# A change to a kernel

A Trainium2 kernel in raw Bass. Each change is traced through the code before it is run; then its result is given, and at the end why.

## The inputs

From the reference program:

~~~python
kernel_name = 'mk_adj_preln_d1_adj_r2_6f2ef9'
~~~

The reference program's inputs, by name, type and shape:

~~~text
x: float32 [16, 512, 384]
adj: float32 [16, 512, 512]
L0_gnn_Wl: float32 [2, 384, 384]
L0_gnn_bl: float32 [2, 384]
L0_gnn_Ws: float32 [2, 384, 384]
L0_gnn_bs: float32 [2, 384]
L0_gnn_Wr: float32 [2, 384, 384]
L0_gnn_br: float32 [2, 384]
L0_gnn_ln_w: float32 [2, 384]
L0_gnn_ln_b: float32 [2, 384]
~~~

## The kernel

This version passes the check below. Parts that the changes do not touch are left out, as marked.

~~~python
from contextlib import ExitStack
import concourse.bass as bass
from concourse import mybir
F32 = mybir.dt.float32
F32R = mybir.dt.float32r
ALU = mybir.AluOpType
ACT = mybir.ActivationFunctionType
P = 128
def build_digcn(nc, x, adj_t, w_t, bl, bs, br, ln_w, ln_b, ln_w0_t, ln_b0_t, out):
    n_graphs, n_rows, dim = x.shape
    layers = w_t.shape[0]
    pairs = n_graphs // 2
    assert pairs > 2
    TILES = n_rows // P
    KB = dim // P
    EXT = dim + 2
    LINE = 64
    HW_ROW = -(-EXT * 4 // LINE) * (LINE // 4)
    scale = 1.0 / float(dim) ** 0.5
    STEPS = 2 * layers
    assert (TILES, layers) == (4, 2)
    PROJ = [(t, n) for t in range(TILES) for n in range(2)]
    SELF = [(t, 2) for t in range(TILES)]
    TURN = [("T", db) for db in range(KB)]
    UNITS_0 = [("P", *p) for p in PROJ + SELF] + TURN
    UNITS_1 = [("P", *p) for p in PROJ[:4]] + [("M",)] + [("P", *p) for p in PROJ[4:] + SELF] + TURN
    ORDERS = [UNITS_0, UNITS_0, UNITS_1, UNITS_1]
    P_ORDER = PROJ + SELF
    ROT = 4
    ALL_UNITS = [(s, u) for s in range(STEPS) for u in ORDERS[s]]
    U_FROM = [0, 1, 2, 2]
    off_at = [0, 3 * P]
    EIGHT = (8, 8, 8, 8)
    FOUR = (4, 4, 4, 4)
    THREE = (3, 3, 3, 3)
    TWO = (2, 2, 2, 2)
    ONE = (1, 1, 1, 1)
    N_P = (12, 12, 12, 12)
    N_E = (0, 0, 4, 4)
    N_M = (0, 0, 1, 1)
    N_Z = (4, 4, 0, 0)
    N_HT = (0, 3, 3, 0)
    N_SHIFT = (1, 1, 0, 0)
    N_DG = (8, 8, 8, 8)
    LEAD_T = KB
    ctx = ExitStack()
    with ctx:
        def sb(name, shape, dt=F32):
            return ctx.enter_context(nc.sbuf_tensor(name, shape, dt))
        def sem(name):
            return ctx.enter_context(nc.semaphore(name))
        w_hi = sb("w_hi", [P, layers, KB, 3 * dim], F32R)
        w_lo = sb("w_lo", [P, layers, KB, 3 * dim], F32R)
        ht_hi = sb("ht_hi", [P, 2, KB, n_rows], F32R)
        ht_lo = sb("ht_lo", [P, 2, KB, n_rows], F32R)
        et_hi = sb("et_hi", [P, TILES, n_rows], F32R)
        et_lo = sb("et_lo", [P, TILES, n_rows], F32R)
        hw_hi = sb("hw_hi", [P, TILES, 2, HW_ROW], F32R)
        hw_lo = sb("hw_lo", [P, TILES, 2, dim], F32R)
        dg = sb("dg", [P, 2, 2, 2, P], F32R)
        e_sb = sb("e_sb", [P, TILES, n_rows])
        adj_sb = [sb(f"adj_{g}", [P, TILES, n_rows]) for g in "ab"]
        x_sb = [sb(f"x_{g}", [P, TILES, dim]) for g in "ab"]
        x_norm = sb("x_norm", [P, TILES, dim])
        z = sb("z", [P, TILES, dim])
        proj = sb("proj", [P, 2, 2, dim])
        u_off = sb("u_off", [P, 5 * P])
        w_stage = sb("w_stage", [P, 3 * dim])
        bias = sb("bias", [P, layers, 3, dim])
        gamma = sb("gamma", [P, dim])
        beta = sb("beta", [P, dim])
        ident = sb("ident", [P, P])
        tri = sb("tri", [P, 2, P])
        diag_junk = sb("diag_junk", [P, TILES, P])
        hs = sb("hs", [P, TILES, EXT])
        minus_half = sb("minus_half", [P, TILES])
        gamma_t = sb("gamma_t", [P, KB])
        beta_t = sb("beta_t", [P, KB])
        neg_max = sb("neg_max", [P, TILES])
        z_sum = sb("z_sum", [P, 2, TILES])
        e_diag = sb("e_diag", [P, TILES])
        den = sb("den", [P, TILES])
        den_eps = sb("den_eps", [P, TILES])
        stats = sb("stats", [P, TILES, 6])
# ... lines 85 to 93 left out
        u_ps = [ctx.enter_context(nc.psum_tensor(f"u_ps{t}", [P, n_rows], F32)) for t in range(TILES)]
        rot_ps = [ctx.enter_context(nc.psum_tensor(f"rot_ps{t}", [P, n_rows], F32)) for t in range(ROT)]
        m_rows = u_off[:, 0:n_rows]
        ht_f32 = x_norm[:, :, :].rearrange("p t n -> p (t n)").rearrange("p (k n) -> p k n", n=n_rows)
        u_raw = sem("u_raw")
        u_full = sem("u_full")
        off_copied = sem("off_copied")
        max_done = sem("max_done")
        exp_done = sem("exp_done")
        masked = sem("masked")
        diag_done = sem("diag_done")
        et_hi_done = sem("et_hi_done")
        et_lo_done = sem("et_lo_done")
        dg_done = sem("dg_done")
        p_ready = sem("p_ready")
# ... lines 109 to 148 left out
        w_lo1_done = sem("w_lo1_done")
        out_stored = sem("out_stored")
        consts = sem("consts")
        zeros_done = sem("zeros_done")
        XS = 2 * TILES + 1
        X_ACT = 2
        def at(it, s, count, per):
            return it * sum(per) + (sum(per[:s]) + count)
        def place(it, s, unit):
            return it * len(ALL_UNITS) + sum(len(ORDERS[r]) for r in range(s)) + ORDERS[s].index(unit)
        def bank(it, s, *unit):
            return rot_ps[place(it, s, unit) % ROT]
        def p_count(t, n):
            return P_ORDER.index((t, n)) + 1
        def all_pairs(body):
            for it in range(pairs):
                body(it, it == 0, it == pairs - 1)
        def rows(dram, graph):
            return dram[graph].rearrange("(t p) n -> p t n", p=P)
        def flat(tile, lo, hi):
            return tile[:, :, :].rearrange("p t n -> p (t n)")[:, lo:hi]
        chunks = [(layer, kb) for layer in range(layers) for kb in range(KB)]
        w_stages = [flat(e_sb, 0, 3 * dim), flat(z, 0, 3 * dim), w_stage[:, :]]
        w_stages += [w_stage[:, :]] * KB
        block = ctx.enter_context(nc.Block())
        @block.sync
        def _(sp):
            def load_w(c):
                layer, kb = chunks[c]
                sp.dma_start(w_stages[c], w_t[layer, kb * P:(kb + 1) * P, :]).then_inc(w_loaded[c], 16)
            def load_bias(layer):
                for n, vec in enumerate((bl, br, bs)):
                    sp.dma_start(bias[:, layer, n, :],
                                 vec[layer:layer + 1, :].to_broadcast([P, dim])).then_inc(bias_loaded[layer], 16)
            for t in range(0, TILES, 2):
# ... lines 184 to 200 left out
            def pair(it, first, last):
# ... lines 202 to 205 left out
                for g in range(2):
                    s = 2 + g
                    if not last:
                        sp.wait_ge(masked, at(it, s, TILES, FOUR))
                        sp.dma_start(adj_sb[g][:, :, :], rows(adj_t, it * 2 + (2 + g))).then_inc(adj_loaded[g], 16)
                        if g == 0:
                            sp.wait_ge(ht_lo_done, LEAD_T + at(it, s, KB, THREE))
                        else:
                            sp.wait_ge(t_ready, LEAD_T + at(it, s, KB, THREE))
                        sp.dma_start(x_norm[:, :, :], rows(x, it * 2 + (2 + g))).then_inc(x_norm_loaded, 16)
                    for t in range(TILES):
# ... lines 217 to 223 left out
        def _(pe):
            def products(dst, pairs_of_operands, first=True, last=True):
                n = len(pairs_of_operands)
                for m, (a_hi, a_lo, b_hi, b_lo) in enumerate(pairs_of_operands):
                    pe.matmul(dst, a_hi, b_hi, start=first and m == 0, stop=False)
                    pe.matmul(dst[:, 0:b_lo.shape[1]], a_hi, b_lo, start=False, stop=False)
                    done = pe.matmul(dst, a_lo, b_hi, start=False, stop=last and m == n - 1)
                return done
            pe.wait_ge(zeros_done, 1)
            for _ in range(5):
                pe.matmul(rot_ps[0][:, :], diag_junk[:, 0, :], flat(diag_junk, 0, n_rows), start=True, stop=True)
            pe.wait_ge(consts, 8)
            pe.wait_ge(x_norm_dve_done, TILES - X_ACT)
            pe.wait_ge(x_norm_act_done, X_ACT)
            for db in range(KB):
                for t in range(TILES):
                    done = pe.transpose(rot_ps[(db - KB) % ROT][:, t * P:(t + 1) * P],
                                        x_norm[:, t, db * P:(db + 1) * P], ident[:, :])
                done.then_inc(t_ready, 1)
            def step(it, s, first, last):
                final = last and s == STEPS - 1
                cur, layer = s % 2, s // 2
                a_t = [ht_hi[:, cur], ht_lo[:, cur]]
                def wait_bank(*unit):
                    k = place(it, s, unit) - ROT
                    if k < 0:
                        return
                    turn, (r, before) = k // len(ALL_UNITS), ALL_UNITS[k % len(ALL_UNITS)]
                    if before[0] == "P":
                        pe.wait_ge(p_freed, at(turn, r, p_count(*before[1:]), N_P))
                    elif before[0] == "T":
                        pe.wait_ge(ht_lo_done, LEAD_T + at(turn, r, before[1] + 1, THREE))
                    else:
                        pe.wait_ge(m_copied, at(turn, r, 1, N_M))
                def scores(t):
                    pe.wait_ge(c_freed, at(it, s, t + 1, FOUR) - TILES)
                    lo, hi = t * P, (t + 1) * P
                    left = U_FROM[t] * P
                    products(u_ps[t][:, left:n_rows],
                             [(a_t[0][:, kb, lo:hi], a_t[1][:, kb, lo:hi],
                               a_t[0][:, kb, left:n_rows], a_t[1][:, kb, left:n_rows])
                              for kb in range(KB)]).then_inc(u_raw, 1)
                def project(t, n):
                    wait_bank("P", t, n)
                    lo, hi = t * P, (t + 1) * P
                    cols = slice(n * dim, (n + 1) * dim)
                    products(bank(it, s, "P", t, n)[:, 0:dim],
                             [(a_t[0][:, kb, lo:hi], a_t[1][:, kb, lo:hi],
                               w_hi[:, layer, kb, cols], w_lo[:, layer, kb, cols])
                              for kb in range(KB)]).then_inc(p_ready, 1)
                def mirror(t):
                    if t < TILES - 1:
                        pe.wait_ge(off_copied, at(it, s, min(t + 1, 2), TWO))
                    for above in range(U_FROM[t]):
                        lo = off_at[above] + (t - above - 1) * P
                        done = pe.transpose(u_ps[t][:, above * P:(above + 1) * P],
                                            u_off[:, lo:lo + P], ident[:, :])
                    done.then_inc(u_full, 1)
                def turn_h(db):
                    src = z if s in (1, 2) else x_norm
                    wait_bank("T", db)
                    for t in range(TILES):
                        done = pe.transpose(bank(it, s, "T", db)[:, t * P:(t + 1) * P],
                                            src[:, t, db * P:(db + 1) * P], ident[:, :])
                    done.then_inc(t_ready, 1)
                def spread_max():
                    pe.wait_ge(max_done, at(it, s, TILES, N_E))
                    wait_bank("M")
                    for t in range(TILES):
                        done = pe.transpose(bank(it, s, "M")[:, t * P:(t + 1) * P],
                                            neg_max[:, t:t + 1].to_broadcast([P, P]), ident[:, :])
                    done.then_inc(m_ready, 1)
                def attend(i):
                    if i == 0:
                        pe.wait_ge(et_lo_done, at(it, s, TILES, FOUR))
                    dst = u_ps[i][:, 0:EXT]
                    lo, hi = i * P, (i + 1) * P
                    for m, j in enumerate(j for j in range(TILES) if j != i):
                        if i == 0:
                            pe.wait_ge(hw_lo_done, at(it, s, 2 * j + 2, EIGHT))
                        n = int(j < i)
                        products(dst, [(et_hi[:, j, lo:hi], et_lo[:, j, lo:hi],
                                        hw_hi[:, j, n, 0:EXT], hw_lo[:, j, n, :])], first=m == 0, last=False)
                    pe.wait_ge(dg_done, at(it, s, 2 * (i + 1), N_DG))
                    products(dst, [(dg[:, i % 2, 0, n, :], dg[:, i % 2, 1, n, :],
                                    hw_hi[:, i, n, 0:EXT], hw_lo[:, i, n, :])
                                   for n in range(2)], first=False).then_inc(c_ready, 1)
                def first_scores():
                    for kb in range(KB):
                        pe.wait_ge(ht_lo_done, kb + 1)
                        for t in range(TILES):
                            lo, hi, left = t * P, (t + 1) * P, U_FROM[t] * P
                            done = products(u_ps[t][:, left:n_rows],
                                            [(a_t[0][:, kb, lo:hi], a_t[1][:, kb, lo:hi],
                                              a_t[0][:, kb, left:n_rows], a_t[1][:, kb, left:n_rows])],
                                            first=kb == 0, last=kb == KB - 1)
                            if kb == KB - 1:
                                done.then_inc(u_raw, 1)
                if first and s == 0:
                    first_scores()
                else:
                    pe.wait_ge(ht_lo_done, LEAD_T + at(it, s, 0, THREE))
                    for t in range(TILES):
                        scores(t)
                if first and s == 0:
                    pe.wait_ge(w_lo0_done, KB)
                if first and s == 2:
                    pe.wait_ge(w_lo1_done, KB)
                project(0, 0)
                project(0, 1)
                for t in range(1, TILES):
                    mirror(t)
                for what in ORDERS[s][2:]:
                    if what[0] == "P":
                        project(*what[1:])
                    elif what[0] == "M":
                        spread_max()
                    elif not final:
                        if what[1] == 0:
                            if s in (1, 2):
                                pe.wait_ge(z_done, at(it, s, 0, N_Z))
                            else:
                                nth = it * 2 + (2 if s == 0 else 3)
                                pe.wait_ge(x_norm_act_done, X_ACT + TILES * (nth - 1))
                        turn_h(what[1])
                for i in range(TILES):
                    attend(i)
            all_pairs(lambda it, first, last: [step(it, s, first, last) for s in range(STEPS)])
        @block.scalar
        def _(act):
            def x_normalise(count, tiles):
                act.wait_ge(x_shift_done, count)
                for t in tiles:
                    act.activation(x_norm[:, t, :], x_norm[:, t, :], ACT.Identity, bias=x_shift[:, t:t + 1],
                                   scale=x_rstd[:, t:t + 1]).then_inc(x_norm_act_done, 1)
            def round_w(c):
                layer, kb = chunks[c]
                act.wait_ge(w_loaded[c], 16)
                act.activation(w_hi[:, layer, kb, :], w_stages[c], ACT.Copy).then_inc(w_hi_done, 1)
            for t in range(1, TILES, 2):
                act.dma_start(x_norm[:, t, :], rows(x, 0)[:, t, :]).then_inc(x_first[t], 16)
            x_normalise(1, range(X_ACT))
            round_w(0)
            for db in range(KB):
                act.wait_ge(t_ready, db + 1)
                act.activation(ht_hi[:, 0, db, :], rot_ps[(db - KB) % ROT][:, :], ACT.Relu).then_inc(ht_hi_done, 1)
            for c in range(1, KB):
                round_w(c)
            def step(it, s, first, last):
                final = last and s == STEPS - 1
                layer = s // 2
                def copy_off(t):
                    act.wait_ge(u_raw, at(it, s, t + 1, FOUR))
                    width = (TILES - 1 - t) * P
                    act.activation(u_off[:, off_at[t]:off_at[t] + width], u_ps[t][:, (t + 1) * P:n_rows],
                                   ACT.Copy).then_inc(off_copied, 1)
                def exp(t):
                    if layer == 0:
                        if t == 0:
                            act.wait_ge(off_copied, at(it, s, 1, TWO))
                        else:
                            act.wait_ge(u_full, at(it, s, t, THREE))
                        act.activation(u_ps[t][:, :], u_ps[t][:, :], ACT.Exp, scale=scale,
                                       accum_out=z_sum[:, s % 2, t:t + 1]).then_inc(exp_done, 1)
                    else:
                        act.wait_ge(shifted, at(it, s, t + 1, N_E))
                        act.activation(u_ps[t][:, :], u_ps[t][:, :], ACT.Exp).then_inc(exp_done, 1)
                def row_sum(t):
                    act.wait_ge(max_done, at(it, s, t + 1, N_E))
                    act.activation(e_sb[:, t, :], u_ps[t][:, :], ACT.Exp, bias=neg_max[:, t:t + 1],
                                   scale=scale, accum_out=z_sum[:, s % 2, t:t + 1]).then_inc(row_sum_done, 1)
                def copy_max():
                    act.wait_ge(m_ready, at(it, s, 1, N_M))
                    act.activation(m_rows, bank(it, s, "M")[:, :], ACT.Copy).then_inc(m_copied, 1)
                def round_proj(t):
                    for n in range(2):
                        act.wait_ge(p_freed, at(it, s, p_count(t, n), N_P))
                        act.activation(hw_hi[:, t, n, 0:dim], proj[:, t % 2, n, :], ACT.Copy).then_inc(hw_hi_done, 1)
                def round_e(i):
                    act.wait_ge(masked, at(it, s, i + 1, FOUR))
                    act.activation(et_hi[:, i, :], e_sb[:, i, :], ACT.Copy).then_inc(et_hi_done, 1)
                def normalise(before):
                    act.wait_ge(shift_done, at(it, before, 1, N_SHIFT))
                    if before == 0:
                        act.wait_ge(out_stored, it * 128 + 16)
                    for t in range(TILES):
                        act.activation(z[:, t, :], hs[:, t, 0:dim], ACT.Identity, bias=shift[:, t:t + 1],
                                       scale=rstd[:, t:t + 1]).then_inc(z_done, 1)
                def round_h(db):
                    act.wait_ge(t_ready, LEAD_T + at(it, s, db + 1, THREE))
                    src, parity = bank(it, s, "T", db)[:, :], 1 - s % 2
                    if s in (0, 3):
                        act.activation(ht_hi[:, parity, db, :], src, ACT.Relu).then_inc(ht_hi_done, 1)
                        return
                    if first and s == 1 and db == 0:
                        act.wait_ge(col_loaded, 32)
                    act.activation(ht_f32[:, db, :], src, ACT.Relu, bias=beta_t[:, db:db + 1],
                                   scale=gamma_t[:, db:db + 1]).then_inc(ht_f32_done, 1)
                    act.wait_ge(ht_f32_done, at(it, s, db + 1, N_HT))
                    act.activation(ht_hi[:, parity, db, :], ht_f32[:, db, :], ACT.Copy).then_inc(ht_hi_done, 1)
                for t in range(2):
                    copy_off(t)
                if s in (1, 2):
                    normalise(s - 1)
                if layer == 0:
                    exp(0)
                    exp(1)
                    round_proj(0)
                    exp(2)
                    exp(3)
                    round_e(0)
                    round_e(1)
                    round_proj(1)
                    round_e(2)
                    round_e(3)
                    if s == 0 and not first:
                        x_normalise(it * 2 + 2, range(0, 2))
                else:
                    row_sum(0)
                    round_proj(0)
                    row_sum(1)
                    row_sum(2)
                    row_sum(3)
                    copy_max()
                    exp(0)
                    exp(1)
                    round_proj(1)
                    exp(2)
                    round_e(0)
                    exp(3)
                    round_e(1)
                    if s == STEPS - 1 and not last:
                        x_normalise(it * 2 + 3, range(0, 2))
                if first and s == 1:
                    round_w(KB + 1)
                round_proj(2)
                if layer == 1:
                    round_e(2)
                    round_e(3)
                if s == 0 and not first:
# ... lines 464 to 478 left out
        def _(dve):
            def x_statistics(t):
                dve.bn_stats(x_stats[:, t, :], x_norm[:, t, :]).then_inc(x_stats_done, 1)
            def x_variance(count):
                for t in range(TILES):
                    dve.bn_aggr(x_mv[:, t, :], x_stats[:, t, :]).then_inc(x_stats_done, 1)
                dve.wait_ge(x_stats_done, (count - 1) * XS + 2 * TILES)
                dve.tensor_scalar(x_var_eps[:, :], x_mv[:, :, 1], 1e-5, None, ALU.add).then_inc(x_stats_done, 1)
            def x_shift_of(count):
                dve.wait_ge(x_rstd_done, count)
                dve.scalar_tensor_tensor(out=x_shift[:, :], in0=x_mv[:, :, 0], scalar=-1.0, in1=x_rstd[:, :],
                                         op0=ALU.mult, op1=ALU.mult).then_inc(x_shift_done, 1)
            def x_normalise_rest():
                for t in range(X_ACT, TILES):
                    dve.tensor_scalar(x_norm[:, t, :], x_norm[:, t, :], x_rstd[:, t:t + 1], x_shift[:, t:t + 1],
                                      ALU.mult, ALU.add).then_inc(x_norm_dve_done, 1)
# ... lines 495 to 504 left out
                dve.wait_ge(ht_hi_done, db + 1)
                dve.scalar_tensor_tensor(out=ht_lo[:, 0, db, :], in0=rot_ps[(db - KB) % ROT][:, :], scalar=0.0,
                                         in1=ht_hi[:, 0, db, :].bitcast(F32), op0=ALU.max,
                                         op1=ALU.subtract).then_inc(ht_lo_done, 1)
            for c in range(1, KB):
                dve.wait_ge(w_hi_done, c + 1)
                dve.tensor_tensor(w_lo[:, 0, c, :], w_stages[c], w_hi[:, 0, c, :].bitcast(F32),
                                  ALU.subtract).then_inc(w_lo0_done, 1)
            dve.wait_ge(w_lo0_done, KB)
            dve.wait_ge(zeros_done, 1)
            dve.wait_ge(consts, 6)
            def step(it, s, first, last):
                final = last and s == STEPS - 1
                g, layer = s % 2, s // 2
                early = first and s == 0
                ahead = None if last else {2: it * 2 + 3, 3: it * 2 + 4}.get(s)
                def row_max(t):
                    if t == 0:
                        dve.wait_ge(off_copied, at(it, s, 1, TWO))
                    else:
                        dve.wait_ge(u_full, at(it, s, t, THREE))
                    dve.tensor_scalar(e_sb[:, t, :], u_ps[t][:, :], -scale, None, ALU.mult, ALU.min,
                                      accum_out=neg_max[:, t:t + 1]).then_inc(max_done, 1)
                def mask(t):
                    if t == 0:
                        dve.wait_ge(adj_loaded[g], it * 16 + 16)
                    dve.wait_ge(exp_done, at(it, s, t + 1, FOUR))
                    dve.tensor_tensor(e_sb[:, t, :], u_ps[t][:, :], adj_sb[g][:, t, :],
                                      ALU.mult).then_inc(masked, 1)
                def e_low(i):
                    dve.wait_ge(et_hi_done, at(it, s, i + 1, FOUR))
                    dve.tensor_tensor(et_lo[:, i, :], e_sb[:, i, :], et_hi[:, i, :].bitcast(F32),
                                      ALU.subtract).then_inc(et_lo_done, 1)
                def shift_scores(t):
                    if t == 0:
                        dve.wait_ge(m_copied, at(it, s, 1, N_M))
                    dve.wait_ge(row_sum_done, at(it, s, t + 1, N_E))
                    dve.scalar_tensor_tensor(out=u_ps[t][:, :], in0=u_ps[t][:, :], scalar=scale, in1=m_rows,
                                             op0=ALU.mult, op1=ALU.add).then_inc(shifted, 1)
                def diagonal(t):
                    dve.wait_ge(masked, at(it, s, t + 1, FOUR))
                    dve.scalar_tensor_tensor(out=diag_junk[:, t, :], in0=e_sb[:, t, t * P:(t + 1) * P],
                                             scalar=1.0, in1=ident[:, :], op0=ALU.mult, op1=ALU.mult,
                                             accum_out=e_diag[:, t:t + 1]).then_inc(diag_done, 1)
                def evacuate(t, n):
                    if first and s in (0, 2) and (t, n) == (0, 0):
                        dve.wait_ge(bias_loaded[layer], 48)
                    dve.wait_ge(p_ready, at(it, s, p_count(t, n), N_P))
                    if n == 2:
                        if t == 0 and s in (1, 2):
                            dve.wait_ge(z_done, at(it, s, 0, N_Z))
                        dst = hs[:, t, 0:dim]
                    else:
                        if t >= 2:
                            dve.wait_ge(hw_lo_done, at(it, s, 2 * t + (n - 3), EIGHT))
                        dst = proj[:, t % 2, n, :]
                    dve.tensor_tensor(dst, bank(it, s, "P", t, n)[:, 0:dim], bias[:, layer, n, :],
                                      ALU.add).then_inc(p_freed, 1)
                def h_low(db):
                    dve.wait_ge(ht_hi_done, LEAD_T + at(it, s, db + 1, THREE))
                    parity = 1 - s % 2
                    hi = ht_hi[:, parity, db, :].bitcast(F32)
                    if s in (0, 3):
                        dve.scalar_tensor_tensor(out=ht_lo[:, parity, db, :], in0=bank(it, s, "T", db)[:, :], scalar=0.0,
                                                 in1=hi, op0=ALU.max, op1=ALU.subtract).then_inc(ht_lo_done, 1)
                    else:
                        dve.tensor_tensor(ht_lo[:, parity, db, :], ht_f32[:, db, :], hi,
                                          ALU.subtract).then_inc(ht_lo_done, 1)
                def denominator(cols, nth):
                    dve.scalar_tensor_tensor(out=den[:, cols], in0=z_sum[:, s % 2, cols], scalar=1e-10,
                                             in1=hs[:, cols, dim], op0=ALU.mult, op1=ALU.add).then_inc(den_done, 1)
                    dve.wait_ge(den_done, at(it, s, nth, ONE))
                    dve.scalar_tensor_tensor(out=den_eps[:, cols], in0=den[:, cols], scalar=1e-12,
                                             in1=den[:, cols], op0=ALU.mult, op1=ALU.mult).then_inc(den_eps_done, 1)
                def variance(cols, nth, aggregated):
                    dve.wait_ge(den_eps_done, at(it, s, nth, ONE))
                    dve.wait_ge(aggr_done, at(it, s, aggregated, FOUR))
                    dve.tensor_tensor(var_eps[:, cols], mv[:, cols, 1], den_eps[:, cols], ALU.add).then_inc(var_done, 1)
                def centre(i):
                    if i == 0 and s == 3:
                        dve.wait_ge(out_stored, it * 128 + 16 * (1 + TILES))
                    if i == 0 and first and s == 2:
                        dve.wait_ge(vec_loaded, 32)
                    dve.scalar_tensor_tensor(out=z[:, i, :], in0=hs[:, i, 0:dim], scalar=mv[:, i, 0:1],
                                             in1=gamma[:, :], op0=ALU.subtract,
                                             op1=ALU.mult).then_inc(centred, 1)
                def affine(t):
                    dve.wait_ge(centred, at(it, s, t + 1, N_E))
                    dve.scalar_tensor_tensor(out=z[:, t, :], in0=z[:, t, :], scalar=rstd[:, t:t + 1],
                                             in1=beta[:, :], op0=ALU.mult,
                                             op1=ALU.add).then_inc(affine_done, 1)
                def add_x(t):
                    if t == 0:
                        dve.wait_ge(x_loaded[g], it * 16 + 16)
                    dve.wait_ge(affine_done, at(it, s, t + 1, N_E))
                    dve.scalar_tensor_tensor(out=z[:, t, :], in0=z[:, t, :], scalar=0.0,
                                             in1=x_sb[g][:, t, :], op0=ALU.max,
                                             op1=ALU.add).then_inc(final_done, 1)
                def finish(i):
                    if i == 0:
                        dve.wait_ge(diag_done, at(it, s, TILES, FOUR))
                        dve.wait_ge(ones_done, at(it, s, 1, ONE))
                    else:
                        dve.wait_ge(stats_done, at(it, s, i, FOUR))
                    dve.wait_ge(c_ready, at(it, s, i + 1, FOUR))
                    dve.scalar_tensor_tensor(out=hs[:, i, 0:dim + 1], in0=hs[:, i, 0:dim + 1],
                                             scalar=e_diag[:, i:i + 1], in1=u_ps[i][:, 0:dim + 1], op0=ALU.mult,
                                             op1=ALU.add).then_inc(c_freed, 1)
                    if i > 0 and not final:
                        aggregate(i - 1)
                    dve.wait_ge(c_freed, at(it, s, i + 1, FOUR))
                    dve.bn_stats(stats[:, i, :], hs[:, i, 0:dim]).then_inc(stats_done, 1)
                def aggregate(i):
                    dve.bn_aggr(mv[:, i, :], stats[:, i, :]).then_inc(aggr_done, 1)
                if layer == 0:
                    mask(0)
                    evacuate(0, 0)
                    evacuate(0, 1)
                    mask(1)
                    mask(2)
                    evacuate(1, 0)
                    mask(3)
                    e_low(0)
                    evacuate(1, 1)
                    e_low(1)
                    e_low(2)
                    evacuate(2, 0)
                    if early:
                        dve.wait_ge(x_norm_loaded, 16)
                        x_statistics(0)
                    e_low(3)
                    diagonal(0)
                    evacuate(2, 1)
                    if early:
                        x_statistics(1)
                    diagonal(1)
                    diagonal(2)
                    diagonal(3)
                else:
                    row_max(0)
                    evacuate(0, 0)
                    evacuate(0, 1)
                    for t in range(1, TILES):
                        row_max(t)
                    evacuate(1, 0)
                    evacuate(1, 1)
                    shift_scores(0)
                    shift_scores(1)
                    evacuate(2, 0)
                    shift_scores(2)
                    shift_scores(3)
                    mask(0)
                    evacuate(2, 1)
                    mask(1)
                    mask(2)
                if early:
                    x_statistics(2)
                    x_statistics(3)
                    dve.wait_ge(x_stats_done, XS + TILES)
                evacuate(3, 0)
                if early:
                    x_variance(2)
                if layer == 1:
                    mask(3)
                    e_low(0)
                evacuate(3, 1)
                if early:
                    x_shift_of(2)
                if layer == 1:
                    e_low(1)
                    evacuate(0, 2)
                    e_low(2)
                    evacuate(1, 2)
                    evacuate(2, 2)
                    e_low(3)
                    evacuate(3, 2)
                    for t in range(TILES):
                        diagonal(t)
                else:
                    for t in range(TILES):
                        evacuate(t, 2)
                if not final:
                    for db in range(KB):
                        h_low(db)
                if final:
                    for i in range(TILES):
                        finish(i)
                        dve.wait_ge(stats_done, at(it, s, i + 1, FOUR))
                        aggregate(i)
                        if i > 0:
                            dve.wait_ge(rstd_done, at(it, s, i, ONE))
                            affine(i - 1)
                            add_x(i - 1)
                        dve.wait_ge(aggr_done, at(it, s, i + 1, FOUR))
                        centre(i)
                    dve.wait_ge(rstd_done, at(it, s, TILES, ONE))
                    affine(TILES - 1)
                    add_x(TILES - 1)
                    return
                for i in range(TILES):
                    finish(i)
                    if layer == 1 and 0 < i < TILES - 1:
                        dve.wait_ge(aggr_done, at(it, s, i, FOUR))
                        centre(i - 1)
                    if ahead is not None and i in (1, 2):
# ... lines 710 to 712 left out
                        x_statistics(2 * i - 1)
                dve.wait_ge(stats_done, at(it, s, TILES, FOUR))
                denominator(slice(0, TILES), 1)
                aggregate(TILES - 1)
                variance(slice(0, TILES), 1, TILES)
                if ahead is not None:
                    dve.wait_ge(x_stats_done, (ahead - 1) * XS + TILES)
                    x_variance(ahead)
                if layer == 0:
                    dve.wait_ge(rstd_done, at(it, s, 1, ONE))
                    dve.scalar_tensor_tensor(out=shift[:, :], in0=mv[:, :, 0], scalar=-1.0, in1=rstd[:, :],
                                             op0=ALU.mult, op1=ALU.mult).then_inc(shift_done, 1)
                    return
                centre(TILES - 2)
                centre(TILES - 1)
# ... lines 728 to 737 left out
        def _(pool):
            pool.memset(ident[:, :], 0.0).then_inc(consts, 1)
            pool.memset(tri[:, :, :], 1.0).then_inc(consts, 1)
            pool.memset(minus_half[:, :], -0.5).then_inc(consts, 1)
            pool.wait_ge(consts, 3)
            pool.affine_select(out=ident[:, :], in_=ident[:, :], compare_op=ALU.not_equal, fill=1.0,
                               base=0, pattern=[[-1, P]], channel_multiplier=1).then_inc(consts, 1)
            pool.affine_select(out=tri[:, 0, :], in_=tri[:, 0, :], compare_op=ALU.is_gt, fill=0.0,
# ... lines 746 to 749 left out
            def x_rstd_of(count):
                pool.wait_ge(x_stats_done, count * XS)
                pool.tensor_tensor(x_rstd[:, :], x_var_eps[:, :], minus_half[:, :], ALU.pow).then_inc(x_rstd_done, 1)
# ... lines 753 to 758 left out
            def split_w(c):
                pool.wait_ge(w_hi_done, c + 1)
                pool.tensor_tensor(w_lo[:, 1, c - KB, :], w_stages[c], w_hi[:, 1, c - KB, :].bitcast(F32),
                                   ALU.subtract).then_inc(w_lo1_done, 1)
            def step(it, s, first, last):
                final = last and s == STEPS - 1
                def set_ones():
                    pool.memset(hs[:, :, dim:EXT], 1.0).then_inc(ones_done, 1)
                def proj_low(t):
                    for n in range(2):
                        pool.wait_ge(hw_hi_done, at(it, s, 2 * t + (n + 1), EIGHT))
                        pool.tensor_tensor(hw_lo[:, t, n, :], proj[:, t % 2, n, :],
                                           hw_hi[:, t, n, 0:dim].bitcast(F32), ALU.subtract).then_inc(hw_lo_done, 1)
                def triangles(i):
                    if i >= 2:
                        pool.wait_ge(c_ready, at(it, s, i - 1, FOUR))
                    for part, src in enumerate((et_hi, et_lo)):
                        if part == 0:
                            pool.wait_ge(et_hi_done, at(it, s, i + 1, FOUR))
                        else:
                            pool.wait_ge(et_lo_done, at(it, s, i + 1, FOUR))
                        block_t = src[:, i, i * P:(i + 1) * P].bitcast(F32)
                        pool.tensor_tensor(dg[:, i % 2, part, :, :], block_t.unsqueeze(1).to_broadcast([P, 2, P]),
                                           tri[:, :, :], ALU.mult).then_inc(dg_done, 1)
                def rstd_of(cols, nth):
                    pool.wait_ge(var_done, at(it, s, nth, ONE))
                    pool.tensor_tensor(rstd[:, cols], var_eps[:, cols], minus_half[:, cols],
                                       ALU.pow).then_inc(rstd_done, 1)
# ... lines 787 to 791 left out
                if s < 2:
# ... lines 793 to 797 left out
                    proj_low(3)
                else:
                    proj_low(2)
                    proj_low(3)
# ... lines 802 to 805 left out
                def close_tile(i):
                    cols = slice(i, i + 1)
                    pool.wait_ge(c_freed, at(it, s, i + 1, FOUR))
                    pool.tensor_scalar(den[:, cols], z_sum[:, s % 2, cols], 1e-10, hs[:, i, dim:dim + 1],
                                       ALU.mult, ALU.add).then_inc(den_done, 1)
                    pool.wait_ge(den_done, at(it, s, i + 1, ONE))
                    pool.tensor_scalar(den_eps[:, cols], den[:, cols], 1e-12, den[:, cols],
                                       ALU.mult, ALU.mult).then_inc(den_eps_done, 1)
                    pool.wait_ge(den_eps_done, at(it, s, i + 1, ONE))
                    pool.wait_ge(aggr_done, at(it, s, i + 1, FOUR))
                    pool.tensor_tensor(var_eps[:, cols], mv[:, cols, 1], den_eps[:, cols], ALU.add).then_inc(var_done, 1)
                    rstd_of(cols, i + 1)
                if final:
# ... lines 819 to 821 left out
                    for i in range(1, TILES):
                        close_tile(i)
                    return
                triangles(2)
                triangles(3)
                if first and s == 0:
                    split_w(KB)
                if first and s == 1:
                    split_w(KB + 2)
                rstd_of(slice(0, TILES), 1)
                if s >= 2 and not last:
                    x_rstd_of(it * 2 + (s + 1))
            all_pairs(lambda it, first, last: [step(it, s, first, last) for s in range(STEPS)])
def kernel(x, adj, L0_gnn_Wl, L0_gnn_bl, L0_gnn_Ws, L0_gnn_bs, L0_gnn_Wr, L0_gnn_br, L0_gnn_ln_w, L0_gnn_ln_b):
# ... lines 836 to 848 left out
    for name, value in data.items():
        a = np.ascontiguousarray(value)
        arrays[f"{name}_dram"] = a
        args[name] = nc.dram_tensor(f"{name}_dram", a.shape, mybir.dt.from_np(a.dtype), kind="ExternalInput").ap()
    args["out"] = nc.dram_tensor("out_dram", x.shape, F32, kind="ExternalOutput").ap()
    build_digcn(nc, **args)
    result = run_bass_kernel_spmd(nc, [arrays], core_ids=[0])
    return result.results[0]["out_dram"]
~~~

## The check

Each version is built for the chip and then run in the instruction-level simulator with its race detector on. The run must end, and the outputs must be finite and agree with the reference within bounds. A version can fail by a data race, a semaphore race, a deadlock, NaN or inf, wrong values, a read of memory that it has not written, or a refusal by the build. The simulator fills memory that was never written with NaN and refuses most reads of bytes that still belong to an earlier tile. The race detector takes semaphore waits and drains, with what follows from them, as order. Queue order serves between TensorE's matmuls and transposes, except in the row-tile case below; on another engine it does not order a compute instruction's write after an earlier compute instruction's read, whatever the distance. It also counts as data races, when nothing orders them, two engines on one PSUM bank and 32-partition quadrant, reads included; two matmuls from different row tiles of one tiling mode into one bank and quadrant; and two Pool instructions in which different Q7 cores both read or both write the same 16 partitions, the cores being counted from each operand's start partition. A wait on an engine's compute instruction covers its earlier compute instructions. Most reads of SBUF or PSUM bytes last written under another tensor's name are refused, padding included.

## Change 1, to the kernel above

~~~diff
--- before.py
+++ after.py
@@ -28,18 +28,21 @@
     P_ORDER = PROJ + SELF
     ROT = 4
     ALL_UNITS = [(s, u) for s in range(STEPS) for u in ORDERS[s]]
-    U_FROM = [0, 1, 2, 2]
-    off_at = [0, 3 * P]
+    SCORED = [slice(0, 3), slice(1, 4), slice(2, 4), slice(0, 4, 3)]
+    OFF_BLOCKS = [slice(1, 3), slice(2, 4), slice(3, 4), slice(0, 1)]
+    OFF_AT = [0, 2, 4, 5]
+    MIRROR_ORDER = (1, 2, 3, 0)
+    MIRRORED = [[(3, 5)], [(0, 0)], [(0, 1), (1, 2)], [(1, 3), (2, 4)]]
     EIGHT = (8, 8, 8, 8)
     FOUR = (4, 4, 4, 4)
     THREE = (3, 3, 3, 3)
-    TWO = (2, 2, 2, 2)
     ONE = (1, 1, 1, 1)
     N_P = (12, 12, 12, 12)
     N_E = (0, 0, 4, 4)
     N_M = (0, 0, 1, 1)
     N_Z = (4, 4, 0, 0)
     N_HT = (0, 3, 3, 0)
+    N_OFF = (4, 4, 4, 4)
     N_SHIFT = (1, 1, 0, 0)
     N_DG = (8, 8, 8, 8)
     LEAD_T = KB
@@ -64,7 +67,7 @@
         x_norm = sb("x_norm", [P, TILES, dim])
         z = sb("z", [P, TILES, dim])
         proj = sb("proj", [P, 2, 2, dim])
-        u_off = sb("u_off", [P, 5 * P])
+        u_off = sb("u_off", [P, 6 * P])
         w_stage = sb("w_stage", [P, 3 * dim])
         bias = sb("bias", [P, layers, 3, dim])
         gamma = sb("gamma", [P, dim])
@@ -163,6 +166,8 @@
         def all_pairs(body):
             for it in range(pairs):
                 body(it, it == 0, it == pairs - 1)
+        def blocks(columns, which):
+            return columns.rearrange("p (b c) -> p b c", c=P)[:, which, :]
         def rows(dram, graph):
             return dram[graph].rearrange("(t p) n -> p t n", p=P)
         def flat(tile, lo, hi):
@@ -258,10 +263,10 @@
                 def scores(t):
                     pe.wait_ge(c_freed, at(it, s, t + 1, FOUR) - TILES)
                     lo, hi = t * P, (t + 1) * P
-                    left = U_FROM[t] * P
-                    products(u_ps[t][:, left:n_rows],
+                    which = SCORED[t]
+                    products(blocks(u_ps[t][:, :], which),
                              [(a_t[0][:, kb, lo:hi], a_t[1][:, kb, lo:hi],
-                               a_t[0][:, kb, left:n_rows], a_t[1][:, kb, left:n_rows])
+                               blocks(a_t[0][:, kb, :], which), blocks(a_t[1][:, kb, :], which))
                               for kb in range(KB)]).then_inc(u_raw, 1)
                 def project(t, n):
                     wait_bank("P", t, n)
@@ -272,12 +277,10 @@
                                w_hi[:, layer, kb, cols], w_lo[:, layer, kb, cols])
                               for kb in range(KB)]).then_inc(p_ready, 1)
                 def mirror(t):
-                    if t < TILES - 1:
-                        pe.wait_ge(off_copied, at(it, s, min(t + 1, 2), TWO))
-                    for above in range(U_FROM[t]):
-                        lo = off_at[above] + (t - above - 1) * P
-                        done = pe.transpose(u_ps[t][:, above * P:(above + 1) * P],
-                                            u_off[:, lo:lo + P], ident[:, :])
+                    pe.wait_ge(off_copied, at(it, s, MIRROR_ORDER.index(t) + 1, N_OFF))
+                    for column, source in MIRRORED[t]:
+                        done = pe.transpose(u_ps[t][:, column * P:(column + 1) * P],
+                                            u_off[:, source * P:(source + 1) * P], ident[:, :])
                     done.then_inc(u_full, 1)
                 def turn_h(db):
                     src = z if s in (1, 2) else x_norm
@@ -294,12 +297,11 @@
                                             neg_max[:, t:t + 1].to_broadcast([P, P]), ident[:, :])
                     done.then_inc(m_ready, 1)
                 def attend(i):
-                    if i == 0:
-                        pe.wait_ge(et_lo_done, at(it, s, TILES, FOUR))
                     dst = u_ps[i][:, 0:EXT]
                     lo, hi = i * P, (i + 1) * P
                     for m, j in enumerate(j for j in range(TILES) if j != i):
                         if i == 0:
+                            pe.wait_ge(et_lo_done, at(it, s, j + 1, FOUR))
                             pe.wait_ge(hw_lo_done, at(it, s, 2 * j + 2, EIGHT))
                         n = int(j < i)
                         products(dst, [(et_hi[:, j, lo:hi], et_lo[:, j, lo:hi],
@@ -312,10 +314,10 @@
                     for kb in range(KB):
                         pe.wait_ge(ht_lo_done, kb + 1)
                         for t in range(TILES):
-                            lo, hi, left = t * P, (t + 1) * P, U_FROM[t] * P
-                            done = products(u_ps[t][:, left:n_rows],
+                            lo, hi, which = t * P, (t + 1) * P, SCORED[t]
+                            done = products(blocks(u_ps[t][:, :], which),
                                             [(a_t[0][:, kb, lo:hi], a_t[1][:, kb, lo:hi],
-                                              a_t[0][:, kb, left:n_rows], a_t[1][:, kb, left:n_rows])],
+                                              blocks(a_t[0][:, kb, :], which), blocks(a_t[1][:, kb, :], which))],
                                             first=kb == 0, last=kb == KB - 1)
                             if kb == KB - 1:
                                 done.then_inc(u_raw, 1)
@@ -330,9 +332,9 @@
                 if first and s == 2:
                     pe.wait_ge(w_lo1_done, KB)
                 project(0, 0)
+                for t in MIRROR_ORDER:
+                    mirror(t)
                 project(0, 1)
-                for t in range(1, TILES):
-                    mirror(t)
                 for what in ORDERS[s][2:]:
                     if what[0] == "P":
                         project(*what[1:])
@@ -374,15 +376,14 @@
                 layer = s // 2
                 def copy_off(t):
                     act.wait_ge(u_raw, at(it, s, t + 1, FOUR))
-                    width = (TILES - 1 - t) * P
-                    act.activation(u_off[:, off_at[t]:off_at[t] + width], u_ps[t][:, (t + 1) * P:n_rows],
+                    width = 2 * P if t < 2 else P
+                    first_block = OFF_BLOCKS[t].start
+                    act.activation(u_off[:, OFF_AT[t] * P:OFF_AT[t] * P + width],
+                                   u_ps[t][:, first_block * P:first_block * P + width],
                                    ACT.Copy).then_inc(off_copied, 1)
                 def exp(t):
                     if layer == 0:
-                        if t == 0:
-                            act.wait_ge(off_copied, at(it, s, 1, TWO))
-                        else:
-                            act.wait_ge(u_full, at(it, s, t, THREE))
+                        act.wait_ge(u_full, at(it, s, MIRROR_ORDER.index(t) + 1, FOUR))
                         act.activation(u_ps[t][:, :], u_ps[t][:, :], ACT.Exp, scale=scale,
                                        accum_out=z_sum[:, s % 2, t:t + 1]).then_inc(exp_done, 1)
                     else:
@@ -421,7 +422,7 @@
                                    scale=gamma_t[:, db:db + 1]).then_inc(ht_f32_done, 1)
                     act.wait_ge(ht_f32_done, at(it, s, db + 1, N_HT))
                     act.activation(ht_hi[:, parity, db, :], ht_f32[:, db, :], ACT.Copy).then_inc(ht_hi_done, 1)
-                for t in range(2):
+                for t in range(TILES):
                     copy_off(t)
                 if s in (1, 2):
                     normalise(s - 1)
@@ -439,11 +440,9 @@
                     if s == 0 and not first:
                         x_normalise(it * 2 + 2, range(0, 2))
                 else:
-                    row_sum(0)
+                    for t in range(TILES):
+                        row_sum(t)
                     round_proj(0)
-                    row_sum(1)
-                    row_sum(2)
-                    row_sum(3)
                     copy_max()
                     exp(0)
                     exp(1)
@@ -519,10 +518,7 @@
                 early = first and s == 0
                 ahead = None if last else {2: it * 2 + 3, 3: it * 2 + 4}.get(s)
                 def row_max(t):
-                    if t == 0:
-                        dve.wait_ge(off_copied, at(it, s, 1, TWO))
-                    else:
-                        dve.wait_ge(u_full, at(it, s, t, THREE))
+                    dve.wait_ge(u_full, at(it, s, MIRROR_ORDER.index(t) + 1, FOUR))
                     dve.tensor_scalar(e_sb[:, t, :], u_ps[t][:, :], -scale, None, ALU.mult, ALU.min,
                                       accum_out=neg_max[:, t:t + 1]).then_inc(max_done, 1)
                 def mask(t):
@@ -617,8 +613,8 @@
                 def aggregate(i):
                     dve.bn_aggr(mv[:, i, :], stats[:, i, :]).then_inc(aggr_done, 1)
                 if layer == 0:
+                    evacuate(0, 0)
                     mask(0)
-                    evacuate(0, 0)
                     evacuate(0, 1)
                     mask(1)
                     mask(2)
@@ -641,11 +637,10 @@
                     diagonal(2)
                     diagonal(3)
                 else:
-                    row_max(0)
                     evacuate(0, 0)
+                    for t in range(TILES):
+                        row_max(t)
                     evacuate(0, 1)
-                    for t in range(1, TILES):
-                        row_max(t)
                     evacuate(1, 0)
                     evacuate(1, 1)
                     shift_scores(0)
~~~

### Trace

1. Hunks in order.
 - Tables: SCORED, OFF_BLOCKS, OFF_AT, MIRROR_ORDER, MIRRORED and N_OFF replace U_FROM, off_at and TWO.
 - `u_off` grows from 5P to 6P columns of fp32.
 - `blocks()` gives a three-dimensional view of 128-column blocks.
 - `scores` and `first_scores` write the selected blocks of `u_ps[t]`.
 - `mirror` has new waits on `off_copied` and new sources, and now covers t=0.
 - `attend` waits on `et_lo_done` per j.
 - PE order: project(0,0), four mirrors, project(0,1).
 - ACT: four `copy_off` calls; `exp` waits on `u_full` under FOUR; the `row_sum` calls are grouped.
 - DVE: `row_max` has new waits, and `evacuate(0, 0)` moves first.

2. Geometry. KB is 3 (THREE counts its increments), so dim=384, n_rows=512 and each `u_ps[t]` is exactly one 2 KiB bank. Row 0 scores blocks 0,1,2; row 1 scores 1,2,3; row 2 scores 2,3; row 3 scores 0 and 3. Copies place (0,1),(0,2) in slots 0,1; (1,2),(1,3) in 2,3; (2,3) in 4; (3,0) in 5. The mirrors fill (1,0) from slot 0, (2,0) and (2,1) from 1 and 2, (3,1) and (3,2) from 3 and 4, and (0,3) from 5. Each missing block receives the transpose of its partner, and all sixteen blocks are filled. Values agree.

3. Is the operand view legal? `blocks(u_ps[3][:, :], slice(0,4,3))` is [128, 2, 128] with block step 384 elements, inside one bank and with partitions in dim 0. The moving operand has the same shape, with 256 columns. `dst[:, 0:b_lo.shape[1]]` takes 0:2 of the block dimension, so the whole destination. For `attend` and `project`, where operands are two-dimensional, it still means columns. `start=True` clears the bank's bits, and only one group is open per bank, so accumulation is sound.

4. Space. In bytes per partition: w 55296, ht 24576, et 16384, hw_hi 12800 (HW_ROW=400), hw_lo 12288, dg 4096, e_sb 8192, adj 16384, x_sb 12288, x_norm+z+proj 18432, u_off 3072, w_stage 4608, bias 9216, gamma+beta 3072, ident+tri+diag_junk 3584, hs 6176. The sum is 210464, plus 232 for the printed small tensors. The total stands at 210696 before the left-out declarations (lines 85 to 93), whose names (mv, stats, rstd, shift kinds) suggest a few hundred bytes. About 208 KiB is 212992. No overflow shows, though the unseen lines cannot be fully counted.

5. Do the `off_copied` waits cover the sources? `at(it, s, MIRROR_ORDER.index(t) + 1, N_OFF)` at it=0, s=0 gives mirror(1)→1, mirror(2)→2, mirror(3)→3, mirror(0)→4. Slot 0 comes from copy 1, slots 1,2 from copies 1,2, slots 3,4 from copies 2,3, slot 5 from copy 4. At it=1, s=2 the base is 16+8=24, so 25 to 28, against four increments in each step. As far as `u_off` data goes, each source is written before it is read.

6. Do those waits also cover the destination banks? ACT runs `copy_off(0)`, `(1)`, `(2)`, `(3)`. `copy_off(1)` waits for `u_raw` 2 and reads `u_ps[1][:, 256:512]`; only its completion raises `off_copied` to 2. The mirror of tile 1 waits for 1 and then runs `pe.transpose(u_ps[t][:, column * P:(column + 1) * P], ...)` with t=1, column 0. That is a TensorE write to bank `u_ps[1]` on all 128 partitions, while ACT may be reading columns 256 to 511 of the same bank. The columns differ, but the Trainium skill's PSUM page says disjoint columns of one bank and quadrant still collide, and asks for a guard by bank and quadrant.

7. Could another edge order that pair? Before mirror(1) in the first step, PE waits on `ht_lo_done`, `w_lo0_done` (3) and `off_copied` (1); project(0,0) has k=0-4<0, so no bank wait. The `w_lo0_done` increments follow `round_w`, which ACT issues before `copy_off`. None follows completion of copy_off(1). In the opposite direction, copy_off(1) waits only for `u_raw`, which is raised by first_scores, before the mirror. Neither side waits for the other. In later steps project(0,0) waits for an earlier T unit through `ht_lo_done`, which belongs to the preceding step. The old line used `min(t + 1, 2)`, so mirror(1) had waited for 2; that coverage is gone.

8. Other trips of the same loop. mirror(2) waits for 2, while copy_off(2), increment 3, reads block 3 of `u_ps[2]`. mirror(3) waits for 3, while copy_off(3), increment 4, reads block 0 of `u_ps[3]`. mirror(0) waits for 4, which covers every copy. So three tiles out of four lack the edge, in every step of every pair.

9. Does the reordering deadlock? PE raises `u_raw` to 4 without ACT's copies; ACT makes four copies; mirrors raise `u_full` to 4; `exp(0)` waits for 4 and `mask(0)` follows. DVE's earlier `evacuate(0, 0)` needs only `p_ready` 1, issued before the mirrors. In layer 1, `row_max(0)` waits for 4, `row_sum` follows the maxima, and `round_proj(0)` needs `p_freed` 2 from `evacuate(0, 1)`, which DVE reaches after the maxima with no wait on `row_sum`. The M unit needs `p_freed` 1 and max_done 4. The chain advances.

10. Readers of completed rows. `exp(t)` and `row_max(t)` wait for index+1 under FOUR, thus for mirror(t). exp(1) waits for 1, but exp(0), ahead of it on ACT, already waited for 4, reached only after all four copies. `m_rows` covers slots 0 to 3; copy_max waits for `m_ready`, which PE raises after the mirrors' reads. The next step's copies follow PE's `c_freed` waits, which DVE raises after its `m_rows` reads.

11. `attend(0)` now waits for `et_lo_done` 2, 3, 4 for j=1,2,3. Its first write to `u_ps[0]` thus needs 2. In both layers all masks or at least mask(0) precede e_low(1) on DVE, so the bank's last reader is covered. TensorE itself first reads `et_lo[:, 0]` in attend(1), after 4. Nothing breaks.

12. Weighing. The copied values and the semaphore totals hold, and no wait cycle appears. What is missing is an edge from copy_off(1), (2) and (3) to the transposes that write the same banks. It is absent on every schedule, met first at mirror(1) of the opening step, and a detector that counts two engines on one bank and quadrant should report it. The forecast is a PSUM data race between ACT's read and TensorE's write on `u_ps[1]`.

Verdict before the run: it fails with a data race (chance of passing: 3 in 100).

### Result

The version failed with a data race.

~~~text
PsumBankConflict: PSUM bank conflict (core 0): Activation READ(u_ps1) and the earlier PE WRITE(u_ps1) both use PSUM bank 1, partitions 0-31, and nothing orders them: the earlier instruction is PE instruction #63 and engine Activation is only synchronized with PE instructions through #47.
Prior Instruction I-351 :  PE Matmult wait:S[off_copied]>=1 out=[dt.float32@u_ps1_set:[[512, 128], [1, 128]]] in=[dt.float32@ident_set:[[128, 128], [1, 128]], dt.float32@u_off_set:[[768, 128], [1, 128]]] start_tensor_calc=True stop_tensor_calc=True is_transpose=True tile_size=(128, 128) tile_position=(0, 0)  update:S[u_full]++1
Current Instruction I-8623 : ACT Activation wait:S[u_raw]>=2 out=[dt.float32@u_off_set+256:[[768, 128], [1, 256]]] in=[dt.float32@u_ps1_set+256:[[512, 128], [1, 256]], 0, 1, 0] func=ActivationFunctionType.Copy  update:S[off_copied]++1
~~~

## Trying a fix

Step 6 found this. The PE Matmult of the message, waiting for `off_copied` >= 1, is mirror(1); the ACT read at +256 of `u_ps1`, raising `off_copied`, is copy_off(1), synchronized only through PE #47, not #63. Step 8 adds tiles 2 and 3. A single later wait in `mirror` serves all.

~~~diff
--- before.py
+++ after.py
@@ -278,5 +278,5 @@
                               for kb in range(KB)]).then_inc(p_ready, 1)
                 def mirror(t):
-                    pe.wait_ge(off_copied, at(it, s, MIRROR_ORDER.index(t) + 1, N_OFF))
+                    pe.wait_ge(off_copied, at(it, s, min(MIRROR_ORDER.index(t) + 2, TILES), N_OFF))
                     for column, source in MIRRORED[t]:
                         done = pe.transpose(u_ps[t][:, column * P:(column + 1) * P],
~~~

The within-step counts become 2, 3, 4 and 4 for mirrors 1, 2, 3 and 0. Each covers the copy that reads the destination bank, and every source slot still. ACT makes all four copies after `u_raw` alone, so the later waits close no cycle, and no total or space changes. Readers of completed rows keep their `u_full` edges. The remaining risk is a second race hidden by the first, perhaps involving left-out lines. Chance of passing: 88 in 100.

The patched version passed the check.

The run confirms, in the simulator and not on a chip, that the patched waits cure the fault and close no wait cycle. The patch adds no order beyond what is needed: counts 2, 3 and 4 for tiles 1, 2 and 3 are exactly those of the copies that read their banks, and tile 0 keeps 4. It gives up only the overlap of a mirror with its own bank's copy. No second race was hidden.

## Why change 1 failed

The deciding rule is the bank-and-quadrant rule of the Trainium skill's PSUM page: disjoint columns do not help.

The old kernel had `min(t + 1, 2)`, thus 2 for tile 1, and no copy read banks 2 and 3.

A chip could be harmed too, if the two accesses overlap in time: by that page such overlap raises `PSUM_COLLISION`, and colliding reads return mostly wrong data. Not run on a chip.

The trace in hindsight. The forecast was right, and step 6 decided it, with step 7 finding no other edge.

Step 7 is false in "waits for an earlier T unit through `ht_lo_done`". Four places before `project(0, 0)` stands the unit P(3, 2), at index 11 of 15 units, or 12 of 16. The wait is therefore on `p_freed` at count 12 of the preceding step. It still orders nothing after `copy_off(1)`.

Step 9 is too narrow in "needs only `p_ready` 1": in the first pair, steps 0 and 2, `evacuate(0, 0)` also waits for `bias_loaded[layer]` 48, which the DMA loads raise and which adds no wait cycle.

The space doubt of step 4 rested on left-out lines; the pass of the patched version, with the same tiles, settles it for the build. That pass also supports steps 3, 9 and 11 in the simulator.

To carry over. When PSUM accesses are reordered or their waits are changed, check not only the data sources but also that some chain of waits orders each access against every other engine's read or write of the same bank and quadrant, even at disjoint columns.
